# A change to a kernel

A Trainium2 kernel in Tile for eight cores. Each change is traced through the code before it is run; then its result is given, and at the end why.

## The inputs

From the reference program:

~~~python
kernel_name = 'mk_prb_d1_jaxref_r8_148c53'
~~~

The reference program's inputs, by name, type and shape, before any split over the cores:

~~~text
L0_attn_x: bfloat16 [8, 256, 256]
L0_attn_w_qkv: bfloat16 [768, 256]
L0_attn_b_qkv: bfloat16 [768]
L0_attn_w_o: bfloat16 [256, 256]
L0_attn_b_o: bfloat16 [256]
L0_ffn_gate_w: bfloat16 [64, 256]
L0_ffn_w_gate_up: bfloat16 [64, 352, 256]
L0_ffn_w_down: bfloat16 [64, 256, 176]
L0_ffn_ws_gate_up: bfloat16 [704, 256]
L0_ffn_ws_down: bfloat16 [256, 352]
~~~

## The kernel

This version passes the check below.

~~~python
import concourse.bass as bass
from concourse import mybir
from concourse.libnrt import PhysicalAddress, get_dma_mask_from_physical, logical_to_physical_core_id
BF = mybir.dt.bfloat16
F32 = mybir.dt.float32
ALU = mybir.AluOpType
AF = mybir.ActivationFunctionType
ET = mybir.EngineType
GROUPS = [list(range(8))]
C = 48
NSL = 8 * C
BIG = 3.0e38
def input_shard_spec():
    ax = ("core_a", "core_b", "hbm")
    return {
        "L0_attn_x": (ax, None, None),
    }
def kernel(tc, ins, outs):
    Kern(tc, ins, outs[0]).run()
class Kern:
    def __init__(self, tc, ins, out):
        self.tc, self.nc, self.ins, self.out = tc, tc.nc, ins, out
    def f(self):
        return self.ps.tile([128, 512], F32, name="psb", tag="b")
    plan = ""
    def bank(self):
        w, self.plan = self.plan[:1] or "t", self.plan[1:]
        return w
    def b(self):
        w = self.bank()
        if w == "a":
            return self.accf.bitcast(BF)
        if w == "s":
            return self.ps.tile([128, 1024], BF, name="psh", tag="b")
        return self.pt.tile([128, 1024], BF, name="ptb", tag="t")
    def ft(self):
        w = self.bank()
        if w == "a":
            return self.accf
        if w == "s":
            return self.f()
        return self.pt.tile([128, 512], F32, name="ptf", tag="t")
    def warm(self, n):
        for _ in range(n):
            self.nc.tensor.matmul(self.accf, self.ones[:], self.wz[:], start=True, stop=True)
    def cp(self, eng, o, i):
        if eng is self.nc.scalar:
            eng.copy(o, i)
        else:
            eng.tensor_copy(o, i)
    def tile(self, shape, dt, name):
        return self.sb.tile(shape, dt, name=name)
    def loads(self):
        nc, ins, tile = self.nc, self.ins, self.tile
        S, A = nc.sync, nc.scalar
        self.x = tile([128, 2, 256], BF, "x")
        S.dma_start(out=self.x[:], in_=ins["L0_attn_x"].rearrange("o (t p) f -> p (o t) f", p=128))
        self.gw = tile([64, 256], BF, "gw")
        S.dma_start(out=self.gw[:], in_=ins["L0_ffn_gate_w"][:, :])
        self.wqkv = tile([128, 6, 256], BF, "wqkv")
        wq = ins["L0_attn_w_qkv"].rearrange("(t p) f -> p t f", p=128)
        S.dma_start(out=self.wqkv[:], in_=wq)
        bq = ins["L0_attn_b_qkv"]
        self.bqk16 = tile([128, 4], BF, "bqk16")
        self.wgu = ins["L0_ffn_w_gate_up"].rearrange("e (u r) f -> r e u f", u=2)
        self.wd = ins["L0_ffn_w_down"].rearrange("e (p i) f -> p e i f", i=2)
        self.wguA = tile([112, 8, 2, 256], BF, "wguA")
        self.wguB = tile([128, 8, 256], BF, "wguB")
        self.wdn = tile([128, 8, 2, 176], BF, "wdn")
        S.dma_start(out=self.bqk16[:], in_=bq[0:512].rearrange("(t p) -> p t", p=128))
        base = S.partition_id() * 8
        for ep in range(4):
            self.load_pair(base, ep)
            if ep == 0:
                self.bv = tile([128, 256], BF, "bv")
                S.dma_start(out=self.bv[:], in_=bq[512:768].rearrange("(o f) -> o f", o=1).broadcast_to([128, 256]))
            if ep == 1:
                self.wo = tile([128, 2, 256], BF, "wo")
                S.dma_start(out=self.wo[:], in_=ins["L0_attn_w_o"].rearrange("(p i) f -> p i f", i=2))
        self.wsg = tile([128, 6, 256], BF, "wsg")
        wsg = ins["L0_ffn_ws_gate_up"]
        S.dma_start(out=self.wsg[:, 0:5], in_=wsg[0:640].rearrange("(t p) f -> p t f", p=128))
        S.dma_start(out=self.wsg[:, 5], in_=wsg[576:704])
        self.wsd = tile([128, 2, 352], BF, "wsd")
        S.dma_start(out=self.wsd[:], in_=ins["L0_ffn_ws_down"].rearrange("(p i) f -> p i f", i=2))
        self.bo = tile([128, 256], BF, "bo")
        S.dma_start(out=self.bo[:], in_=ins["L0_attn_b_o"].rearrange("(o f) -> o f", o=1).broadcast_to([128, 256]))
    def load_pair(self, base, ep):
        S = self.nc.sync
        e2 = slice(2 * ep, 2 * ep + 2)
        src = bass.ds(base + 2 * ep, 2)
        for u in range(2):
            S.dma_start(out=self.wguA[:, e2, u], in_=self.wgu[0:112, src, u])
        for u in range(2):
            S.dma_start(out=self.wguB[64 * u:64 * u + 64, e2], in_=self.wgu[112:176, src, u])
        S.dma_start(out=self.wdn[:, e2], in_=self.wd[:, src])
    def consts(self):
        nc, tile = self.nc, self.tile
        P, V = nc.gpsimd, nc.vector
        self.ones = tile([128, 128], BF, "ones")
        V.memset(self.ones[:], 1.0)
        self.scre = tile([128, 2], F32, "scre")
        V.memset(self.scre[:], 0.0)
        self.nc.scalar.activation(self.scre[:], self.scre[:], AF.Exp)
        self.wz = tile([128, 512], BF, "wz")
        V.memset(self.wz[:], 0.0)
        self.mhalf = tile([128, 2], F32, "mhalf")
        V.memset(self.mhalf[:], -0.5)
        self.Lx = tile([128, 2, 66], F32, "Lx")
        V.memset(self.Lx[:, :, 64:66], BIG)
        self.vaug = tile([128, 2, 16, 17], BF, "vaug")
        V.memset(self.vaug[:, :, :, 16:17], 1.0)
        self.ident = tile([128, 128], BF, "ident")
        P.affine_select(out=self.ident[:], in_=self.ones[:], compare_op=ALU.is_equal, fill=0.0, base=0,
                        pattern=[[-1, 128]], channel_multiplier=1)
        self.pidx = tile([128, 2], mybir.dt.int32, "pidx")
        P.iota(self.pidx[:], pattern=[[16, 2]], base=0, channel_multiplier=1)
        self.cvi = tile([128, 2], mybir.dt.int32, "cvi")
        P.iota(self.cvi[:], pattern=[[128, 2]], base=0, channel_multiplier=1)
        self.tri = tile([128, 128], BF, "tri")
        P.affine_select(out=self.tri[:], in_=self.ones[:], compare_op=ALU.is_gt, fill=0.0, base=0,
                        pattern=[[1, 128]], channel_multiplier=-1)
        self.iota = tile([128, 32, 8], BF, "iota")
        P.iota(self.iota[:], pattern=[[1, 32], [0, 8]], base=-64, channel_multiplier=0,
               allow_small_or_imprecise_dtypes=True)
    def consts2(self):
        nc, tile = self.nc, self.tile
        P = nc.gpsimd
        self.thr = tile([128, 3, 64], F32, "thr")
        P.memset(self.thr[:, 0:2], 32.0)
        P.memset(self.thr[:, 2], float(C))
        self.cv = tile([128, 2, 256], BF, "cv")
        P.memset(self.cv[:], -64.0)
        self.at = tile([128, 2, 16, 16], BF, "at")
        P.memset(self.at[:], 0.0)
        self.a1 = [tile([128, C, 8], BF, "a1_%d" % i) for i in range(3)]
        for a1 in self.a1:
            P.memset(a1[0:64], 0.0)
    def parity(self):
        V, tile = self.nc.vector, self.tile
        pm = tile([128, 2], mybir.dt.int32, "pmi")
        V.tensor_scalar(pm[:], self.pidx[:], 16, None, ALU.bitwise_and)
        self.par = tile([128, 2], F32, "par")
        V.tensor_scalar(self.cvi[:], self.cvi[:], 3, None, ALU.arith_shift_right)
        self.cvf = tile([128, 2], F32, "cvf")
        V.tensor_copy(self.cvf[:], self.cvi[:])
        V.tensor_scalar(self.par[:], pm[:], 1.0 / 16.0, None, ALU.mult)
    def logits(self):
        nc, tile = self.nc, self.tile
        V, A, P, T = nc.vector, nc.scalar, nc.gpsimd, nc.tensor
        p1, p2 = self.b(), self.b()
        for h in range(2):
            for t in range(2):
                T.transpose(p1[:, h * 256 + t * 128:h * 256 + t * 128 + 128], self.x[:, t, h * 128:h * 128 + 128],
                            self.ident[:])
        for h in range(2):
            T.transpose(p2[:, h * 64:h * 64 + 64], self.gw[:, h * 128:h * 128 + 128], self.ident[0:64, 0:64])
        xg = tile([128, 512], BF, "xg")
        gwT = tile([128, 2, 64], BF, "gwT")
        A.copy(xg[:], p1[:, 0:512])
        V.tensor_copy(gwT[:].rearrange("p a b -> p (a b)"), p2[:, 0:128])
        self.stats_b()
        gT = [gwT[:, h] for h in range(2)]
        self.pl = pl = self.f()
        self.pg = self.f()
        self.warm(1)
        for h in range(2):
            T.matmul(self.pg[:, 0:64], self.ones[:], gT[h], start=(h == 0), stop=(h == 1))
        for t in range(2):
            for h in range(2):
                T.matmul(pl[:, t * 64:t * 64 + 64], xg[:, h * 256 + t * 128:h * 256 + t * 128 + 128], gT[h],
                         start=(h == 0), stop=(h == 1))
    def stats(self):
        nc, tile = self.nc, self.tile
        V, P = nc.vector, nc.gpsimd
        st6 = tile([128, 2, 6], F32, "st6")
        self.mv = mv = tile([128, 2, 2], F32, "mv")
        for t in range(2):
            V.bn_stats(st6[:, t], self.x[:, t])
        for t in range(2):
            V.bn_aggr(mv[:, t], st6[:, t])
    def stats_b(self):
        nc, tile, mv = self.nc, self.tile, self.mv
        V, P = nc.vector, nc.gpsimd
        var2 = tile([128, 2], F32, "var2")
        V.tensor_scalar(var2[:], mv[:, :, 1], 1e-5, None, ALU.add)
        self.nm = nm = tile([128, 2], F32, "nm")
        V.tensor_scalar(nm[:], mv[:, :, 0], -1.0, None, ALU.mult)
        self.rstd = rstd = tile([128, 2], F32, "rstd")
        P.tensor_tensor(rstd[:], var2[:], self.mhalf[:], ALU.pow)
    def topk(self):
        nc, tile = self.nc, self.tile
        V, A, pl, nm = nc.vector, nc.scalar, self.pl, self.nm
        sg = tile([128, 64], F32, "sgs")
        V.tensor_copy(sg[:], self.pg[:, 0:64])
        v8 = tile([128, 2, 8], F32, "v8")
        for t in range(2):
            V.scalar_tensor_tensor(self.Lx[:, t, 0:64], sg[:], nm[:, t:t + 1], pl[:, t * 64:t * 64 + 64], ALU.mult, ALU.add)
        for t in range(2):
            V.max(v8[:, t], self.Lx[:, t, 0:64])
        V.memset(v8[:, :, 6:8], BIG)
        rep = tile([128, 2, 66], F32, "rep")
        for t in range(2):
            V.match_replace(rep[:, t], v8[:, t], self.Lx[:, t], -BIG)
        self.M = M = tile([128, 2, 64], BF, "M")
        V.tensor_tensor(M[:], rep[:, :, 0:64], self.Lx[:, :, 0:64], ALU.not_equal)
        Mn = self.Mn = tile([128, 64], BF, "Mn")
        V.tensor_scalar(Mn[:], M[:, 1], -1.0, None, ALU.mult)
        self.nb = nb = tile([128, 2], F32, "nb")
        V.scalar_tensor_tensor(nb[:], v8[:, :, 0], -1.0, self.rstd[:], ALU.mult, ALU.mult)
        self.xn = xn = tile([128, 2, 256], BF, "xn")
        for t in range(2):
            nc.gpsimd.tensor_scalar(xn[:, t], self.x[:, t], nm[:, t:t + 1], self.rstd[:, t:t + 1], ALU.add, ALU.mult)
    def positions(self):
        nc, tile = self.nc, self.tile
        V, T, M = nc.vector, nc.tensor, self.M
        self.pp = pp = self.f()
        T.matmul(pp[:, 0:128], self.tri[:], M[:].rearrange("p t e -> p (t e)"), start=True, stop=True)
        T.matmul(pp[:, 128:256], self.ones[:], M[:].rearrange("p t e -> p (t e)"), start=True, stop=True)
        for t in range(2):
            T.matmul(pp[:, 256:320], self.ones[:], M[:, t], start=(t == 0), stop=(t == 1))
        Mn = self.Mn
        self.posm = posm = tile([128, 2, 8, 8], BF, "posm")
        for t in range(2):
            V.scalar_tensor_tensor(posm[:, t].rearrange("p j d -> p d j"),
                                   pp[:, t * 64:t * 64 + 64].rearrange("p (d j) -> p d j", d=8),
                                   (-64.0, 33.0)[t], (M[:, 0], Mn[:])[t].rearrange("p (d j) -> p d j", d=8),
                                   ALU.add, ALU.mult)
        self.S = tile([128, 2, 8, 32, 8], BF, "S")
    def onehot(self, jp):
        js = slice(2 * jp, 2 * jp + 2)
        for t in range(2):
            self.nc.vector.tensor_tensor(self.S[:, t, js], self.posm[:, t, js].unsqueeze(2).broadcast_to([128, 2, 32, 8]),
                                         self.iota[:].unsqueeze(1).broadcast_to([128, 2, 32, 8]), ALU.is_equal)
    def overflow(self):
        V, tile = self.nc.vector, self.tile
        self.over = tile([128, 3, 64], F32, "over")
        V.tensor_tensor(self.over[:], self.pp[:, 128:320].rearrange("p (a b) -> p a b", a=3), self.thr[:], ALU.is_gt)
        self.ovft = tile([128, 1], F32, "ovft")
        self.ovf = self.ovft[:]
    def exps(self):
        A, tile = self.nc.scalar, self.tile
        self.E = tile([128, 2, 64], F32, "E")
        self.Z = tile([128, 2], F32, "Z")
        for t in range(2):
            A.activation(self.E[:, t], self.Lx[:, t, 0:64], AF.Exp, bias=self.nb[:, t:t + 1], scale=self.rstd[:, t:t + 1],
                         accum_out=self.Z[:, t:t + 1])
    def weights(self):
        V, tile = self.nc.vector, self.tile
        over = self.over
        sm = tile([128, 2], F32, "sm")
        self.EM = EM = tile([128, 2, 64], F32, "EM")
        for t in range(2):
            V.scalar_tensor_tensor(EM[:, t], self.E[:, t], 0.0, self.M[:, t], ALU.add, ALU.mult, accum_out=sm[:, t:t + 1])
        V.reduce_max(self.ovf, over[:].rearrange("p a b -> p (a b)"), axis=mybir.AxisListType.X)
        den = tile([128, 2], F32, "den")
        V.scalar_tensor_tensor(den[:], self.Z[:], 1e-20, sm[:], ALU.mult, ALU.add)
        self.rden = tile([128, 2], F32, "rden")
        ok = tile([128, 1], F32, "ok")
        V.tensor_scalar(ok[:], self.ovf, -1.0, 1.0, ALU.mult, ALU.add)
        V.reciprocal(self.rden[:], den[:])
        self.rok = tile([128, 2], F32, "rok")
        V.tensor_scalar(self.rok[:], self.rden[:], ok[:, 0:1], None, ALU.mult)
    def weights_b(self):
        V, tile, EM, rok = self.nc.vector, self.tile, self.EM, self.rok
        self.W = tile([128, 2, 8, 8], BF, "W")
        for t in range(2):
            V.tensor_scalar(self.W[:, t].rearrange("p j d -> p d j"), EM[:, t].rearrange("p (d j) -> p d j", d=8),
                            rok[:, t:t + 1], None, ALU.mult)
    def gather(self, jp, engs, units=(0, 1, 2, 3), warm=0, pool=None):
        T = self.nc.tensor
        for u in units:
            jj, h = u // 2, u % 2
            j = 2 * jp + jj
            pg = (pool or self.f)()
            if u == 0:
                self.warm(warm)
            for t in range(2):
                T.matmul(pg[:, t * 128:t * 128 + 256], self.xn[:, t, h * 128:h * 128 + 128],
                         self.S[:, t, j].rearrange("p c d -> p (c d)"), start=(t == 0), stop=(t == 1),
                         skip_group_check=True)
            self.cp(engs[u], self.xs[:, jp, :, h, jj, :].rearrange("p d c -> p c d"),
                    pg[:, 0:NSL].rearrange("p (c d) -> p c d", c=C))
    def send_x(self, jp):
        cc = self.cc
        inc = cc.remote_dma_broadcast_einops(
            self.xr[:, jp].rearrange("p r h j c -> p r (h j c)"), self.xs[:, jp].rearrange("p d h j c -> p d (h j c)"),
            remote_sem=cc.sems[jp], rearrange="R p S f -> S p R f")
        cc.wait_inc(cc.sems[jp], inc, acquire=[self.xr[:, jp]])
    def slots_by_row(self):
        T, V, S = self.nc.tensor, self.nc.vector, self.nc.sync
        p1 = self.b()
        for w, src in enumerate((self.posm, self.W)):
            T.transpose(p1[:, w * 128:w * 128 + 128], src[:].rearrange("p t j d -> p (t j d)"), self.ident[:])
        pw = self.tile([128, 2, 128], BF, "pw")
        V.tensor_copy(pw[:], p1[:, 0:256].rearrange("p (a b) -> p a b", a=2))
        scr = self.dr.tile([8, 16, 256], BF, name="scr")
        S.dma_start(out=scr[:].rearrange("d a f -> a d f"), in_=pw[:].rearrange("p w m -> p (w m)"))
        self.PW = self.tile([128, 2, 8, 2, 128], BF, "PW")
        S.dma_start(out=self.PW[:].rearrange("p t j w m -> p (t j w m)"),
                    in_=scr[:].rearrange("d a f -> d (a f)").unsqueeze(0).broadcast_to([16, 8, 4096]))
    def comb(self, j, eng=None):
        V, P = self.nc.vector, eng or self.nc.gpsimd
        ge = self.tile([128, 2, 2, 128], BF, "ge%d" % j)
        V.tensor_tensor(ge[:], self.PW[:, :, j, 0].unsqueeze(1).broadcast_to([128, 2, 2, 128]),
                        self.cv[:].rearrange("p k (t m) -> p k t m", t=2), ALU.is_equal)
        P.tensor_tensor(self.G[:, j], ge[:], self.PW[:, :, j, 1].unsqueeze(1).broadcast_to([128, 2, 2, 128]), ALU.mult)
    def acc_of(self, t):
        return (self.acc[:, t].rearrange("p a b -> p (a b)"), self.acc2)[t == 1 and self.acc2 is not None]
    acc2 = None
    def scatter(self, j, ts=(0, 1), start=False):
        T = self.nc.tensor
        for t in ts:
            for k in range(2):
                T.matmul(self.acc_of(t), self.G[:, j, k, t], self.yr[:, j, t + k],
                         start=start and k == 0, stop=(j == 7 and k == 1), skip_group_check=True)
    def qkv_w(self, part):
        T, V = self.nc.tensor, self.nc.vector
        if part == 0:
            self.wqkT = self.tile([128, 2, 512], BF, "wqkT")
            self.wvT = self.tile([128, 2, 256], BF, "wvT")
            p1 = self.b()
            for h in range(2):
                for e in range(4):
                    T.transpose(p1[:, h * 512 + e * 128:h * 512 + e * 128 + 128], self.wqkv[:, e, h * 128:h * 128 + 128],
                                self.ident[:])
            self.nc.scalar.copy(self.wqkT[:].rearrange("p a b -> p (a b)"), p1[:])
        else:
            p1 = self.b()
            for h in range(2):
                for e in range(2):
                    T.transpose(p1[:, h * 256 + e * 128:h * 256 + e * 128 + 128],
                                self.wqkv[:, 4 + e, h * 128:h * 128 + 128], self.ident[:])
            self.nc.scalar.copy(self.wvT[:].rearrange("p a b -> p (a b)"), p1[:, 0:512])
    def xn_t(self):
        T, V = self.nc.tensor, self.nc.vector
        p1 = self.b()
        for h in range(2):
            for t in range(2):
                T.transpose(p1[:, h * 256 + t * 128:h * 256 + t * 128 + 128], self.xn[:, t, h * 128:h * 128 + 128],
                            self.ident[:])
        self.xnT = self.tile([128, 2, 256], BF, "xnT")
        self.nc.scalar.copy(self.xnT[:], p1[:, 0:512].rearrange("p (a b) -> p a b", a=2))
    def qk_prep(self):
        P = self.nc.gpsimd
        self.bqk = self.tile([128, 4], F32, "bqk")
        P.tensor_copy(self.bqk[:], self.bqk16[:])
        self.bqm = self.tile([128, 2, 2], F32, "bqm")
        for par in range(2):
            P.tensor_scalar(self.bqm[:, par], self.bqk[:, 0:2], self.par[:, 1 - par:2 - par], None, ALU.mult)
        self.qT = self.tile([128, 2, 2, 256], BF, "qT")
        self.kT = self.tile([128, 2, 256], BF, "kT")
    def qk(self, g, engs):
        T, A, V = self.nc.tensor, self.nc.scalar, self.nc.vector
        pq = self.f()
        for w in range(2):
            c0 = w * 256 + g * 128
            for h in range(2):
                T.matmul(pq[:, w * 256:w * 256 + 256], self.wqkT[:, h, c0:c0 + 128], self.xnT[:, h],
                         start=(h == 0), stop=(h == 1))
        if engs[0] is A:
            A.activation(self.kT[:, g], pq[:, 256:512], AF.Identity, bias=self.bqk[:, 2 + g:3 + g])
        else:
            V.tensor_scalar(self.kT[:, g], pq[:, 256:512], self.bqk[:, 2 + g:3 + g], None, ALU.add)
        for par in range(2):
            if engs[1 + par] is A:
                A.activation(self.qT[:, par, g], pq[:, 0:256], AF.Identity, bias=self.bqm[:, par, g:g + 1],
                             scale=self.par[:, 1 - par:2 - par])
            else:
                V.tensor_scalar(self.qT[:, par, g], pq[:, 0:256], self.bqk[:, g:g + 1], self.par[:, 1 - par:2 - par],
                                ALU.add, ALU.mult)
    def vproj(self):
        T, V = self.nc.tensor, self.nc.vector
        for t in range(2):
            pv = self.f()
            for h in range(2):
                T.matmul(pv[:, 0:256], self.xnT[:, h, t * 128:t * 128 + 128], self.wvT[:, h], start=(h == 0), stop=(h == 1))
            V.tensor_tensor(self.vaug[:, t, :, 0:16], pv[:, 0:256].rearrange("p (g d) -> p g d", d=16),
                            self.bv[:].rearrange("p (g d) -> p g d", d=16), ALU.add)
    def scores(self, g, par):
        T, A = self.nc.tensor, self.nc.scalar
        if g == 0 and par == 0:
            self.probs = self.tile([128, 16, 2, 256], BF, "probs")
        sps = [self.f() for _ in range(4)]
        for k in range(2):
            for i in range(4):
                r = slice(32 * i, 32 * i + 32)
                T.matmul(sps[i][:, k * 256:k * 256 + 256], self.kT[r, g, k * 128:k * 128 + 128], self.qT[r, par, g, :],
                         start=True, stop=True)
        for i in range(4):
            A.activation(self.probs[:, 8 * g + 2 * i + par].rearrange("p k q -> p (k q)"), sps[i][:], AF.Exp, scale=0.25)
    def pv(self, g, pool=None):
        T, V = self.nc.tensor, self.nc.vector
        if g == 0:
            self.good = self.tile([128, 2, 16], mybir.dt.int32, "good")
            self.ngood = self.tile([128, 2], F32, "ngood")
        po = (pool or self.f)()
        for q in range(2):
            for i in range(8):
                c0 = q * 136 + i * 17
                for k in range(2):
                    T.matmul(po[:, c0:c0 + 17], self.probs[:, 8 * g + i, k, q * 128:q * 128 + 128],
                             self.vaug[:, k, 8 * g + i], start=(k == 0), stop=(k == 1))
        pov = po[:, 0:272].rearrange("p (q g d) -> p q g d", q=2, d=17)
        z = pov[:, :, :, 16]
        good = self.good[:, :, 8 * g:8 * g + 8]
        lo = self.wk.tile([128, 2, 8], F32, name="lo")
        V.tensor_scalar(lo[:], z, 1e-30, None, ALU.is_ge)
        V.scalar_tensor_tensor(good, z, 1e30, lo[:], ALU.is_le, ALU.mult, accum_out=self.ngood[:, g:g + 1])
        rec = self.wk.tile([128, 2, 8], F32, name="rec")
        V.reciprocal(rec[:], z)
        atr = self.wk.tile([128, 2, 8, 16], BF, name="atr")
        V.tensor_tensor(atr[:], pov[:, :, :, 0:16], rec[:].unsqueeze(3).broadcast_to([128, 2, 8, 16]), ALU.mult)
        V.copy_predicated(self.at[:, :, 8 * g:8 * g + 8], good.unsqueeze(3).broadcast_to([128, 2, 8, 16]), atr[:])
    def flag_a(self):
        V = self.nc.vector
        self.fb8 = self.tile([128, 1], BF, "flagb")
        fs = self.tile([128, 1], F32, "flags")
        V.reduce_sum(fs[:], self.ngood[:], axis=mybir.AxisListType.X)
        V.scalar_tensor_tensor(self.fb8[:], fs[:], 32.0, self.ovf, ALU.is_lt, ALU.max)
    def flag_b(self):
        V, T = self.nc.vector, self.nc.tensor
        pf = self.f()
        T.matmul(pf[:, 0:1], self.ones[:], self.fb8[:], start=True, stop=True)
        self.fi = self.tile([128, 1], mybir.dt.int32, "flagi")
        V.tensor_scalar(self.fi[:], pf[:, 0:1], 1.0, None, ALU.min)
    def flag_c(self):
        self.reg = self.nc.values_load(self.fi[0:1, 0:1], min_val=0, max_val=1)
    def fallback(self):
        tc, nc = self.tc, self.nc
        T, V, A, S = nc.tensor, nc.vector, nc.scalar, nc.sync
        wk, tile = self.fb, self.tile
        ats = tile([128, 2, 16, 16], BF, "ats")
        qs = tile([128, 2, 256], BF, "qs")
        V.tensor_tensor(qs[:], self.qT[:, 0], self.qT[:, 1], ALU.add)
        hi = tile([128, 8], mybir.dt.int32, "hi")
        nc.gpsimd.iota(hi[:], pattern=[[-16, 8]], base=0, channel_multiplier=1)
        hm = tile([128, 8], F32, "hm")
        V.tensor_scalar(hi[:], hi[:], 4, None, ALU.arith_shift_right)
        V.tensor_scalar(hm[:], hi[:], 0.0, None, ALU.is_equal)
        with tc.For_i(0, 2) as g:
            with tc.For_i(0, 8) as h:
                mc = wk.tile([128, 1], F32, name="fmc")
                V.tensor_copy(mc[:], hm[:, bass.ds(h, 1)])
                for q in range(2):
                    qh = wk.tile([128, 128], BF, name="fqh")
                    V.tensor_scalar(qh[:], qs[:, bass.ds(g, 1), q * 128:q * 128 + 128], mc[:, 0:1], None, ALU.mult)
                    ss = self.f()
                    T.matmul(ss[:, 0:256], qh[:], self.kT[:, bass.ds(g, 1), :], start=True, stop=True)
                    mx = wk.tile([128, 1], F32, name="fmx")
                    V.reduce_max(mx[:], ss[:, 0:256], axis=mybir.AxisListType.X)
                    V.tensor_scalar(mx[:], mx[:], -0.25, None, ALU.mult)
                    pr = wk.tile([128, 256], BF, name="fpr")
                    A.activation(pr[:], ss[:, 0:256], AF.Exp, scale=0.25, bias=mx[:, 0:1])
                    pp = self.b()
                    for k in range(2):
                        T.transpose(pp[:, k * 128:k * 128 + 128], pr[:, k * 128:k * 128 + 128], self.ident[:])
                    pT = wk.tile([128, 256], BF, name="fpT")
                    V.tensor_copy(pT[:], pp[:, 0:256])
                    po = self.f()
                    for k in range(2):
                        T.matmul(po[:, 0:17], pT[:, k * 128:k * 128 + 128], self.vaug[:, k, bass.ds(g * 8 + h, 1)],
                                 start=(k == 0), stop=(k == 1))
                    rc = wk.tile([128, 1], F32, name="frc")
                    V.reciprocal(rc[:], po[:, 16:17])
                    V.tensor_scalar(ats[:, q, bass.ds(g * 8 + h, 1)], po[:, 0:16], rc[:, 0:1], None, ALU.mult)
        badm = tile([128, 2, 16], mybir.dt.int32, "badm")
        V.tensor_scalar(badm[:], self.good[:], 0.0, None, ALU.is_equal)
        atz = tile([128, 2, 16, 16], BF, "atz")
        V.memset(atz[:], 0.0)
        V.copy_predicated(atz[:], badm[:].unsqueeze(3).broadcast_to([128, 2, 16, 16]), ats[:])
        atT = tile([128, 2, 256], BF, "fatT")
        p1 = self.b()
        for k in range(2):
            for q in range(2):
                T.transpose(p1[:, k * 256 + q * 128:k * 256 + q * 128 + 128],
                            atz[:, q].rearrange("p g d -> p (g d)")[:, k * 128:k * 128 + 128], self.ident[:])
        V.tensor_copy(atT[:], p1[:, 0:512].rearrange("p (a b) -> p a b", a=2))
        for t in range(2):
            py = self.f()
            for k in range(2):
                T.matmul(py[:, 0:256], atT[:, k, t * 128:t * 128 + 128], self.woT[:, k], start=(k == 0), stop=(k == 1))
            ex = self.extra[:, t].rearrange("p a b -> p (a b)")
            V.tensor_tensor(ex, ex, py[:, 0:256], ALU.add)
        Wd = tile([128, 2, 64], F32, "Wd")
        rd = tile([128, 2], F32, "rd")
        V.tensor_scalar(rd[:], self.rden[:], self.ovf, None, ALU.mult)
        for t in range(2):
            V.tensor_scalar(Wd[:, t], self.EM[:, t], rd[:, t:t + 1], None, ALU.mult)
        with tc.For_i(0, 64) as e:
            wA = wk.tile([112, 2, 256], BF, name="fwA")
            wB = wk.tile([128, 256], BF, name="fwB")
            wD = wk.tile([128, 2, 176], BF, name="fwD")
            for u in range(2):
                S.dma_start(out=wA[:, u], in_=self.wgu[0:112, bass.ds(e, 1), u])
                S.dma_start(out=wB[64 * u:64 * u + 64], in_=self.wgu[112:176, bass.ds(e, 1), u])
            S.dma_start(out=wD[:], in_=self.wd[:, bass.ds(e, 1)])
            gT = wk.tile([128, 2, 352], BF, name="fgT")
            dT = wk.tile([128, 2, 256], BF, name="fdT")
            self.w_trans(wA[:], wB[:], wD[:], gT[:].rearrange("p a b -> p (a b)"), dT[:].rearrange("p a b -> p (a b)"), V, V)
            wc = wk.tile([128, 2, 1], F32, name="fwc")
            V.tensor_copy(wc[:], Wd[:, :, bass.ds(e, 1)])
            pgs = [self.f() for _ in range(3)]
            for m in range(3):
                c0, n = 112 * m, 112 if m < 2 else 128
                for h in range(2):
                    T.matmul(pgs[m][0:n, 0:256], gT[:, h, c0:c0 + n], self.xnT[:, h], start=(h == 0), stop=(h == 1))
            s0 = wk.tile([128, 256], BF, name="fs0")
            s1 = wk.tile([128, 256], BF, name="fs1")
            a0 = wk.tile([128, 256], BF, name="fa0")
            a1 = wk.tile([128, 256], BF, name="fa1")
            A.activation(s0[0:112], pgs[0][0:112, 0:256], AF.Silu)
            A.activation(s1[64:128], pgs[2][0:64, 0:256], AF.Silu)
            V.memset(a1[0:64], 0.0)
            V.tensor_tensor(a0[0:112], s0[0:112], pgs[1][0:112, 0:256], ALU.mult)
            V.tensor_tensor(a1[64:128], s1[64:128], pgs[2][64:128, 0:256], ALU.mult)
            for t in range(2):
                py = self.f()
                T.matmul(py[:, 0:256], a0[0:112, t * 128:t * 128 + 128], dT[0:112, 0], start=True, stop=False)
                T.matmul(py[:, 0:256], a1[:, t * 128:t * 128 + 128], dT[:, 1], start=False, stop=True)
                ex = self.extra[:, t].rearrange("p a b -> p (a b)")
                V.scalar_tensor_tensor(ex, py[:, 0:256], wc[:, t, 0:1], ex, ALU.mult, ALU.add)
    def wo_t(self):
        T, V = self.nc.tensor, self.nc.vector
        self.woT = self.tile([128, 2, 256], BF, "woT")
        p1 = self.b()
        for k in range(2):
            for o in range(2):
                T.transpose(p1[:, k * 256 + o * 128:k * 256 + o * 128 + 128], self.wo[:, o, k * 128:k * 128 + 128], self.ident[:])
        V.tensor_copy(self.woT[:], p1[:, 0:512].rearrange("p (a b) -> p a b", a=2))
    def at_t(self, eng):
        T = self.nc.tensor
        self.atT = self.tile([128, 2, 256], BF, "atT")
        p1 = self.b()
        for k in range(2):
            for q in range(2):
                T.transpose(p1[:, k * 256 + q * 128:k * 256 + q * 128 + 128],
                            self.at[:, q].rearrange("p g d -> p (g d)")[:, k * 128:k * 128 + 128], self.ident[:])
        self.cp(eng, self.atT[:], p1[:, 0:512].rearrange("p (a b) -> p a b", a=2))
    def attn_b(self, k):
        T = self.nc.tensor
        for t in range(2):
            T.matmul(self.acc[:, t].rearrange("p a b -> p (a b)"), self.atT[:, k, t * 128:t * 128 + 128], self.woT[:, k],
                     start=(t == 0 and k == 0), stop=False, skip_group_check=True)
    def w_trans(self, wA, wB, wD, oG, oD, ea, eb, warm=0):
        T = self.nc.tensor
        p1 = self.b()
        self.warm(warm)
        for h in range(2):
            for u in range(2):
                T.transpose(p1[:, h * 352 + u * 112:h * 352 + u * 112 + 112], wA[:, u, h * 128:h * 128 + 128],
                            self.ident[0:112, 0:112])
            T.transpose(p1[:, h * 352 + 224:h * 352 + 352], wB[:, h * 128:h * 128 + 128], self.ident[:])
        self.cp(ea, oG, p1[:, 0:704])
        p1 = self.b()
        for k in range(2):
            for i in range(2):
                T.transpose(p1[:, k * 256 + i * 128:k * 256 + i * 128 + 128], wD[:, i, 48 * k:48 * k + 128], self.ident[:])
        self.cp(eb, oD, p1[:, 0:512])
    def exp_w(self, e, ea, eb, warm=0):
        self.w_trans(self.wguA[:, e], self.wguB[:, e], self.wdn[:, e], self.wguT[:, e].rearrange("p a b -> p (a b)"),
                     self.wdT[:, e].rearrange("p a b -> p (a b)"), ea, eb, warm)
    def shared_w(self, h, eng, eng2=None):
        T, V = self.nc.tensor, self.nc.vector
        if h == 0:
            self.wsgT = self.tile([128, 2, 704], BF, "wsgT")
            self.wsdT = self.tile([128, 3, 256], BF, "wsdT")
        p1 = self.b()
        if h < 2:
            for e in range(6):
                c0 = 128 * e if e < 5 else 576
                T.transpose(p1[:, c0:c0 + 128], self.wsg[:, e, h * 128:h * 128 + 128], self.ident[:])
            self.cp(eng, self.wsgT[:, h], p1[:, 0:704])
        else:
            for m in range(3):
                n = 128 if m < 2 else 96
                for i in range(2):
                    T.transpose(p1[0:n, m * 256 + i * 128:m * 256 + i * 128 + 128], self.wsd[:, i, m * 128:m * 128 + n],
                                self.ident[:])
            self.cp(eng, self.wsdT[:, 0:2], p1[:, 0:512].rearrange("p (a b) -> p a b", a=2))
            self.cp(eng2, self.wsdT[0:96, 2], p1[0:96, 512:768])
    def shared(self, m):
        T, V, A = self.nc.tensor, self.nc.vector, self.nc.scalar
        if m == 0:
            self.acts = self.tile([128, 3, 256], BF, "acts")
        n = 128 if m < 2 else 96
        pm = self.f()
        for u in range(2):
            for h in range(2):
                c0 = u * 352 + m * 128
                T.matmul(pm[0:n, u * 256:u * 256 + 256], self.wsgT[:, h, c0:c0 + n], self.xnT[:, h],
                         start=(h == 0), stop=(h == 1))
        sil = self.wk.tile([128, NSL], BF, name="sil")
        A.activation(sil[0:n, 0:256], pm[0:n, 0:256], AF.Silu)
        V.tensor_tensor(self.acts[0:n, m], sil[0:n, 0:256], pm[0:n, 256:512], ALU.mult)
    def shared_b(self, t):
        T, acts = self.nc.tensor, self.acts
        for m in range(3):
            n = 128 if m < 2 else 96
            T.matmul(self.acc_of(t), acts[0:n, m, t * 128:t * 128 + 128], self.wsdT[0:n, m],
                     start=False, stop=False, skip_group_check=True)
    def expert(self, j, order=(0, 2, 1)):
        T, V, A = self.nc.tensor, self.nc.vector, self.nc.scalar
        jp, jj = j // 2, j % 2
        pgs = [self.f() for _ in range(3)]
        for m in order:
            c0, n = 112 * m, 112 if m < 2 else 128
            for h in range(2):
                T.matmul(pgs[m][0:n, 0:NSL], self.wguT[:, j, h, c0:c0 + n], self.xr[:, jp, :, h, jj, :],
                         start=(h == 0), stop=(h == 1))
        wk = self.wk
        s0 = wk.tile([128, NSL], BF, name="sil")
        s1 = wk.tile([128, NSL], BF, name="sil1")
        a0 = wk.tile([128, C, 8], BF, name="a0")
        a1 = self.a1[j % 3]
        A.activation(s0[0:112], pgs[0][0:112, 0:NSL], AF.Silu)
        A.activation(s1[64:128], pgs[2][0:64, 0:NSL], AF.Silu)
        return s0, s1, a0, a1, pgs
    def act(self, st):
        V = self.nc.vector
        s0, s1, a0, a1, pgs = st
        V.tensor_tensor(a0[0:112], s0[0:112].rearrange("p (r c) -> p c r", r=8),
                        pgs[1][0:112, 0:NSL].rearrange("p (r c) -> p c r", r=8), ALU.mult)
        V.tensor_tensor(a1[64:128], s1[64:128].rearrange("p (r c) -> p c r", r=8),
                        pgs[2][64:128, 0:NSL].rearrange("p (r c) -> p c r", r=8), ALU.mult)
        return a0, a1
    def down(self, j, a, engs=None, pool=None):
        cc = self.cc
        T, V, A = self.nc.tensor, self.nc.vector, self.nc.scalar
        a0f = a[0][:].rearrange("p c r -> p (c r)")
        a1f = a[1][:].rearrange("p c r -> p (c r)")
        engs = engs or (A, V)
        for k0, n, eng in ((0, 2, engs[0]), (2, 1, engs[1])):
            py = (pool or self.f)()
            for k in range(k0, k0 + n):
                o = py[:, (k - k0) * 256:(k - k0) * 256 + 256]
                T.matmul(o, a0f[0:112, k * 128:k * 128 + 128], self.wdT[0:112, j, 0], start=True, stop=False)
                T.matmul(o, a1f[:, k * 128:k * 128 + 128], self.wdT[:, j, 1], start=False, stop=True)
            self.cp(eng, self.ys[:, j, k0:k0 + n].rearrange("p a b -> p (a b)"), py[:, 0:n * 256])
        inc = cc.remote_dma_broadcast_einops(
            self.yr[:, j].rearrange("p k h -> p (k h)"), self.ys[:, j].rearrange("p k h -> p (k h)"),
            remote_sem=cc.sems[4 + j], rearrange="R (c S) f -> S (c R) f", sizes={"c": 16})
        cc.wait_inc(cc.sems[4 + j], inc, acquire=[self.yr[:, j]])
    def slot_ids(self):
        for k in range(2):
            self.nc.gpsimd.tensor_scalar(self.cv[:, k], self.cv[:, k], self.cvf[:, k:k + 1], None, ALU.add)
    def to_rank0(self, out, dst, src, sem):
        cc = self.cc
        for arm in self.tc.SwitchCoreId([ET.Pool, ET.SP]):
            me = arm.logical % 8
            chip = [logical_to_physical_core_id(arm.logical - me + r, arm.node_id_4) for r in range(8)]
            to = PhysicalAddress.from_phys(chip[0], node_id=arm.node_id_4)
            cc.remote_dma(dst[:, me], src, remote_sem=sem, pid=to.pnc, routing_id=to.rid,
                          dma_engine_mask=get_dma_mask_from_physical(chip[me], chip[0]))
            if me == 0:
                cc.wait_inc(sem, sum(get_dma_mask_from_physical(c, chip[0]).bit_count() for c in chip), acquire=[dst])
                self.nc.sync.dma_start(out=out, in_=dst)
    def extra_init(self):
        for t in range(2):
            self.nc.gpsimd.tensor_tensor(self.extra[:, t], self.x[:, t].rearrange("p (q i) -> p i q", i=2),
                                         self.bo[:].rearrange("p (q i) -> p i q", i=2), ALU.add)
    def run(self):
        from contextlib import ExitStack
        tc, nc, tile = self.tc, self.nc, self.tile
        V, A, P, T = nc.vector, nc.scalar, nc.gpsimd, nc.tensor
        PS = bass.MemoryType.PSUM
        order = {ET.PE, ET.DVE, ET.Activation, ET.Pool}
        with ExitStack() as st:
            self.sb = st.enter_context(tc.tile_pool(name="sb", bufs=1))
            self.wk = st.enter_context(tc.tile_pool(name="wk", bufs=3))
            self.fb = st.enter_context(tc.tile_pool(name="fb", bufs=1))
            self.dr = st.enter_context(tc.tile_pool(name="dr", bufs=1, space=bass.MemoryType.DRAM))
            self.pt = st.enter_context(tc.tile_pool(name="pt", bufs=2, space=PS))
            self.xs = tile([128, 4, 8, 2, 2, C], BF, "xs")
            self.xr = tile([128, 4, 8, 2, 2, C], BF, "xr")
            self.ys = tile([128, 8, 3, 256], BF, "ys")
            self.yr = tile([128, 8, 3, 256], BF, "yr")
            fin = [tile([128, 256], BF, "fin%d" % t) for t in range(2)]
            every = [tile([128, 8, 256], BF, "every%d" % t) for t in range(2)]
            self.wguT = tile([128, 8, 2, 352], BF, "wguT")
            self.wdT = tile([128, 8, 2, 256], BF, "wdT")
            self.G = tile([128, 8, 2, 2, 128], BF, "G")
            self.extra = tile([128, 2, 2, 128], F32, "extra")
            self.cc = cc = st.enter_context(tc.collective(
                replica_groups=GROUPS, sems=14, shared_outs=[self.xr[:], self.yr[:], every[0][:], every[1][:]]))
            self.ps = st.enter_context(tc.tile_pool(name="ps", bufs=5, space=PS))
            self.pa = st.enter_context(tc.tile_pool(name="pa", bufs=1, space=PS))
            self.acc = self.pa.tile([128, 2, 2, 128], F32, name="acc")
            self.accf = self.acc[:].rearrange("p a b c -> p (a b c)")
            with tc.manual_schedule(engines=order):
                self.loads()
                self.consts()
                self.parity()
                self.stats()
                self.warm(4)
                self.logits()
                self.topk()
                self.qk_prep()
                self.qkv_w(0)
                self.warm(2)
                self.consts2()
                self.positions()
                self.xn_t()
                self.warm(1)
                self.onehot(0)
                self.onehot(1)
                self.exps()
                self.gather(0, (V, A, V, A))
                self.send_x(0)
                self.exp_w(0, V, A)
                self.overflow()
                self.gather(1, (V, A, V, A))
                self.send_x(1)
                A.activation(self.scre[:], self.scre[:], AF.Silu)
                self.exp_w(1, V, V)
                self.qk(0, (V, V, V))
                e0 = self.expert(0)
                self.onehot(2)
                a0 = self.act(e0)
                e1 = self.expert(1)
                self.qkv_w(1)
                self.qk(1, (A, A, A))
                self.exp_w(2, V, V)
                a1 = self.act(e1)
                self.down(0, a0)
                self.vproj()
                self.gather(2, (V, A, V, A))
                self.send_x(2)
                e2 = self.expert(2)
                self.onehot(3)
                a2 = self.act(e2)
                self.down(1, a1)
                self.exp_w(3, V, A)
                self.gather(3, (V, A, V, A))
                self.send_x(3)
                e3 = self.expert(3)
                self.plan = "ta" "tt" "a" "tt" "at" "ta" "t" "ta" "t" "t" "a" "t" "ta" "a" "t"
                self.weights()
                a3 = self.act(e3)
                self.down(2, a2, (V, V), self.ft)
                self.scores(0, 0)
                self.weights_b()
                self.exp_w(4, V, V)
                self.slots_by_row()
                self.scores(0, 1)
                self.exp_w(5, V, V)
                self.slot_ids()
                self.extra_init()
                self.down(3, a3, (V, V), self.ft)
                self.scores(1, 0)
                self.exp_w(6, V, V)
                self.pv(0, self.ft)
                self.scores(1, 1)
                self.exp_w(7, V, V)
                self.wo_t()
                e4 = self.expert(4, (0, 1, 2))
                self.shared_w(0, V)
                a4 = self.act(e4)
                self.shared_w(1, V)
                self.pv(1, self.ft)
                e5 = self.expert(5, (0, 1, 2))
                self.down(4, a4, None, self.ft)
                a5 = self.act(e5)
                e6 = self.expert(6, (0, 1, 2))
                self.shared_w(2, A, A)
                self.at_t(V)
                self.comb(1)
                self.comb(0, V)
                self.comb(2)
                self.down(5, a5, None, self.ft)
                self.attn_b(0)
                self.attn_b(1)
                self.comb(3)
                self.scatter(0)
                a6 = self.act(e6)
                self.comb(4, V)
                self.flag_a()
                e7 = self.expert(7, (0, 1, 2))
                self.scatter(1)
                self.comb(5)
                self.down(6, a6, None, self.ft)
                a7 = self.act(e7)
                self.comb(6)
                self.shared(0)
                self.scatter(2)
                self.comb(7)
                self.shared(1)
                self.down(7, a7, (A, V), self.ft)
                self.scatter(3)
                V.tensor_tensor(self.extra[:, 1], self.acc[:, 1], self.extra[:, 1], ALU.add)
                self.flag_b()
                self.shared(2)
                self.acc2 = self.f()[:, 0:256]
                self.scatter(4, (0,))
                self.flag_c()
            with tc.If(self.reg > 0):
                self.fallback()
            with tc.manual_schedule(engines=order):
                o = self.out.rearrange("b (t p) f -> t p b f", p=128)
                for t in range(2):
                    if t == 0:
                        for j in (5, 6, 7):
                            self.scatter(j, (0,))
                    else:
                        for j in (4, 5, 6, 7):
                            self.scatter(j, (1,), start=(j == 4))
                    self.shared_b(t)
                    a = (self.acc[:, 0], self.acc2.rearrange("p (a b) -> p a b", a=2))[t]
                    V.tensor_tensor(fin[t][:].rearrange("p (q i) -> p i q", i=2), a, self.extra[:, t], ALU.add)
                    self.to_rank0(o[t], every[t][:], fin[t][:], cc.sems[12 + t])
~~~

## The check

Each version is built for the chip and then run in the instruction-level simulator with its race detector on. The run must end, and the outputs must be finite and agree with the reference within bounds. A version can fail by a data race, a semaphore race, a deadlock, NaN or inf, wrong values, a read of memory that it has not written, or a refusal by the build. The simulator fills memory that was never written with NaN and refuses most reads of bytes that still belong to an earlier tile. Tile gives a tile its slot at its first write; tiles of one tag take their slots in the order in which the code first writes them, while other ready work may be reordered; a deadlock over slots is found when the kernel is built.

## Change 1, to the kernel above

~~~diff
--- before.py
+++ after.py
@@ -262,7 +262,7 @@
         self.rok = tile([128, 2], F32, "rok")
         V.tensor_scalar(self.rok[:], self.rden[:], ok[:, 0:1], None, ALU.mult)
     def weights_b(self):
-        V, tile, EM, rok = self.nc.vector, self.tile, self.EM, self.rok
+        V, tile, EM, rok = self.nc.gpsimd, self.tile, self.EM, self.rok
         self.W = tile([128, 2, 8, 8], BF, "W")
         for t in range(2):
             V.tensor_scalar(self.W[:, t].rearrange("p j d -> p d j"), EM[:, t].rearrange("p (d j) -> p d j", d=8),
@@ -299,12 +299,12 @@
         self.PW = self.tile([128, 2, 8, 2, 128], BF, "PW")
         S.dma_start(out=self.PW[:].rearrange("p t j w m -> p (t j w m)"),
                     in_=scr[:].rearrange("d a f -> d (a f)").unsqueeze(0).broadcast_to([16, 8, 4096]))
-    def comb(self, j, eng=None):
-        V, P = self.nc.vector, eng or self.nc.gpsimd
+    def comb(self, j, engs="VP"):
+        E, M = (dict(V=self.nc.vector, P=self.nc.gpsimd)[e] for e in engs)
         ge = self.tile([128, 2, 2, 128], BF, "ge%d" % j)
-        V.tensor_tensor(ge[:], self.PW[:, :, j, 0].unsqueeze(1).broadcast_to([128, 2, 2, 128]),
+        E.tensor_tensor(ge[:], self.PW[:, :, j, 0].unsqueeze(1).broadcast_to([128, 2, 2, 128]),
                         self.cv[:].rearrange("p k (t m) -> p k t m", t=2), ALU.is_equal)
-        P.tensor_tensor(self.G[:, j], ge[:], self.PW[:, :, j, 1].unsqueeze(1).broadcast_to([128, 2, 2, 128]), ALU.mult)
+        M.tensor_tensor(self.G[:, j], ge[:], self.PW[:, :, j, 1].unsqueeze(1).broadcast_to([128, 2, 2, 128]), ALU.mult)
     def acc_of(self, t):
         return (self.acc[:, t].rearrange("p a b -> p (a b)"), self.acc2)[t == 1 and self.acc2 is not None]
     acc2 = None
@@ -331,7 +331,7 @@
                 for e in range(2):
                     T.transpose(p1[:, h * 256 + e * 128:h * 256 + e * 128 + 128],
                                 self.wqkv[:, 4 + e, h * 128:h * 128 + 128], self.ident[:])
-            self.nc.scalar.copy(self.wvT[:].rearrange("p a b -> p (a b)"), p1[:, 0:512])
+            self.pvw = p1
     def xn_t(self):
         T, V = self.nc.tensor, self.nc.vector
         p1 = self.b()
@@ -697,13 +697,14 @@
                 self.topk()
                 self.qk_prep()
                 self.qkv_w(0)
-                self.warm(2)
+                self.plan = "a" "t"
+                self.qkv_w(1)
                 self.consts2()
                 self.positions()
                 self.xn_t()
-                self.warm(1)
                 self.onehot(0)
                 self.onehot(1)
+                A.copy(self.wvT[:].rearrange("p a b -> p (a b)"), self.pvw[:, 0:512])
                 self.exps()
                 self.gather(0, (V, A, V, A))
                 self.send_x(0)
@@ -718,7 +719,6 @@
                 self.onehot(2)
                 a0 = self.act(e0)
                 e1 = self.expert(1)
-                self.qkv_w(1)
                 self.qk(1, (A, A, A))
                 self.exp_w(2, V, V)
                 a1 = self.act(e1)
@@ -764,8 +764,6 @@
                 e6 = self.expert(6, (0, 1, 2))
                 self.shared_w(2, A, A)
                 self.at_t(V)
-                self.comb(1)
-                self.comb(0, V)
                 self.comb(2)
                 self.down(5, a5, None, self.ft)
                 self.attn_b(0)
@@ -773,7 +771,7 @@
                 self.comb(3)
                 self.scatter(0)
                 a6 = self.act(e6)
-                self.comb(4, V)
+                self.comb(4, "VV")
                 self.flag_a()
                 e7 = self.expert(7, (0, 1, 2))
                 self.scatter(1)
~~~

### Trace

1. The hunks in order.
   - `weights_b`: its two `tensor_scalar` writes into `self.W` go from the vector engine to gpsimd. Operands are `EM`, `rok` and `W`, all SBUF.
   - `comb`: the signature becomes `engs="VP"`. The compare runs on `E`, the multiply on `M`. Buffers are `ge%d`, `G[:, j]`, `PW`, `cv`.
   - `qkv_w` part 1: the scalar copy into `wvT` is replaced by `self.pvw = p1`.
   - `run`, early: `warm(2)` and `warm(1)` go. `self.plan = "a" "t"`, then `qkv_w(1)`, come after `qkv_w(0)`. An `A.copy` from `pvw` into `wvT` lands after `onehot(1)`.
   - `run`, middle: the old `qkv_w(1)` call goes.
   - `run`, late: `comb(1)` and `comb(0, V)` go.
   - `run`, late: `comb(4, V)` becomes `comb(4, "VV")`.

2. `weights_b` on gpsimd. Is the form legal there? The input `EM[:, t]` is F32 `[128, 8, 8]` as a rearranged view, the scalar `rok[:, t:t + 1]` is F32 `[128, 1]`, and the output is BF. All are SBUF tiles from `self.tile`, so the ban on gpsimd touching PSUM does not arise. The kernel already issues `nc.gpsimd.tensor_scalar(xn[:, t], ... nm[:, t:t + 1], self.rstd[:, t:t + 1], ...)` with per-partition scalars and a BF output. `EM` and `rok` are written in `weights()` on vector, an earlier call, and the reader is `slots_by_row`, a later call that transposes `self.W` on the tensor engine. Tile derives those cross-engine waits from the accesses. `M`, used as a mask in `EM`, is untouched.

3. Can the move into the Pool queue form a cycle? `W` feeds `pw`, `scr`, `PW` and the combs. The calls before it in program order (`send_x`, `down(2)`) depend on `xs`, `ys` and their sources, none of which is `W` or `PW`. No earlier item waits for a later one, so no cycle is visible in the printed lines.

4. `qkv_w(1)` in its new place. `self.plan` is "at". `bank()` returns "a" for this call, so `p1 = self.accf.bitcast(BF)`. `accf` is 512 F32, so 1024 BF. The transposes write columns h*256 + e*128: 0, 128, 256, 384, ending at 512, in range. The next `b()` is in `xn_t` and takes "t". After that the plan is empty, so `exp_w(0)` and its successors get the default "t", as they did before.

5. Is `accf` overwritten before the `A.copy` reads it? Tensor work between: `positions` uses `self.f()`, tag b of pool `ps`; `xn_t` uses tag t of `pt`. Both `warm` calls in that span are removed. `gather(0, ...)` has `warm=0`, so `range(0)` gives no matmul. The next writer of `accf` is far later, with the second plan string, and Tile orders it after the read since it is the same tile. The earlier writers are `warm(4)` and the `warm(1)` in `logits`, on the same engine and earlier. Does the bank keep has_written bits that could make the transposes accumulate? The Trainium skill's PSUM page says a transpose of 1- or 2-byte elements never accumulates and overwrites, so stale zeros from the warm matmuls do not enter.

6. `wvT` is allocated by `self.tile` in part 0, which ran before. Its only write is the moved copy, columns 0:512, into a `[128, 2, 256]` view of 512 columns. `vproj` reads it well afterwards. The input `wqkv[:, 4 + e]` comes from the same DMA that `qkv_w(0)` already needs. The name `pvw` is set before it is read. This place closes.

7. `comb` call forms. Default "VP" yields the vector compare and gpsimd multiply, as the old default did. "VV" yields vector for both, which is what `comb(4, V)` gave. A leftover call with an engine object would break the iteration `for e in engs`; the two such calls were `comb(0, V)`, removed, and `comb(4, V)`, rewritten. The local name `M` in `comb` shadows nothing used there.

8. The removed combs: who writes `G[:, 0]` and `G[:, 1]` now? The only writer of `G` in the class is the multiply in `comb`, into `self.G[:, j]`. The calls left in `run` are `comb(2)`, `comb(3)`, `comb(4, "VV")`, `comb(5)`, `comb(6)`, `comb(7)`. Could the diff re-add j = 0 and 1 elsewhere? The added lines in `run` are the plan line, `qkv_w(1)`, the `A.copy` and `comb(4, "VV")`. The hunk headers agree: offset +1 after the early hunk, 0 after the next, -2 after the two deletions, so no unseen insertion sits between. No memset covers `G` either: `consts2` clears `thr`, `cv`, `at` and `a1` only.

9. Does anything read them? `self.scatter(0)` stays, after `comb(3)`. Its first trip is t=0, k=0: `T.matmul(self.acc_of(0), self.G[:, 0, 0, 0], self.yr[:, 0, 0], ...)`. That stationary operand is 128 x 128 BF never written. All four trips of `scatter(0)` and all four of `scatter(1)` read such blocks. A middle call, `scatter(2)`, reads written data, as does the last, `scatter(7)`.

10. Might the bytes hold something from an earlier tile? `G` belongs to pool `sb` with `bufs=1` and its own name, and its slot as a whole is claimed at the first write, by `comb(2)`, before `scatter(0)`. So Tile sees a placed tile and has a slot address; the region for j = 0, 1 is simply unwritten and filled with NaN. The products would enter `acc`, be added to `extra[:, 1]`, and reach `fin`. No condition skips these calls.

11. Weighing. The engine moves and the `accf` reuse close. The unwritten read in `scatter(0)` happens on every core and every schedule, with no dependence on timing. The first event is the read of unwritten `G[:, 0]`; NaN in `acc` and the outputs would only follow from it. The forecast is a failure by reading memory that was never written, with NaN as the nearest alternative label.

Verdict before the run: it reads memory that it has not written, or goes out of bounds (chance of passing: 2 in 100).

### Result

The version read memory that it had not written, or went out of bounds.

~~~text
concourse.bass_interp.WorkerFailure: Worker process crashed during simulation: 2 (exit code 1), 3 (exit code 1), 4 (exit code 1), 5 (exit code 1), 6 (exit code 1), 7 (exit code 1), 8 (exit code 1)
Worker 2 raised RuntimeError: Attempt to read data for sbuf tensor G_118 (id: 16) accessed memory that's uninitialized
(The other workers' errors are in this exception's `raised`, and on stderr.)
~~~

## Trying a fix

Steps 8 and 9 found it: the message's tensor `G_118` is `self.G`, whose blocks 0 and 1 lost their only writers, while `scatter(0)` and `scatter(1)` still read them. The repair restores both combs, in the new call form, ahead of `scatter(0)`.

~~~diff
--- before.py
+++ after.py
@@ -765,4 +765,6 @@
                 self.shared_w(2, A, A)
                 self.at_t(V)
+                self.comb(1)
+                self.comb(0, "VV")
                 self.comb(2)
                 self.down(5, a5, None, self.ft)
~~~

All eight blocks of `G` are written before their scatters. The restored combs read `PW` and `cv`, both filled earlier, and use the engines that the passing kernel used; each `ge` tile has its own name, so the space total returns to that of the passing kernel. The remaining risk is a second fault in the moved `qkv_w(1)` or in `weights_b` on gpsimd, where the operands and queue orders look sound. Chance of passing: 92 in 100.

The patched version passed the check.

The run confirms that the restored combs end the uninitialized read and that no second fault follows in the simulator; the patched version was not run on a chip. The patch cures the fault by computing blocks 0 and 1 again. It gives up only the removal of the two calls; the new `comb` signature, the gpsimd `weights_b` and the early `qkv_w(1)` stay. No run tested those hunks alone.

## Why change 1 failed

The deciding rule comes from the check's description: a version can fail by a read of memory that it has not written, as the matmuls of `scatter(0)` do here. A slot given to the whole tile by one block's write does not make the other blocks written. Before the change, `comb(1)` and `comb(0, V)` protected these reads. On a chip (not run) the matmul would multiply `yr` by whatever bytes SBUF held and add that to `acc`, so the output would be wrong there too; this follows from the code.

The trace in hindsight. The forecast was right, by the real cause. Step 8 decided it, with the only writer of `G` and the indices left; step 9 found the readers, and its count of four matmuls each for `scatter(0)` and `scatter(1)` holds.

Step 3, on cycles through the Pool queue, rested on printed order without tracing every slot. The failing version was built, which rules out a deadlock over slots, but its run stops at the read of `G` and does not settle the rest. The patched version keeps the gpsimd `weights_b` and the early `qkv_w(1)` and passed, which settles both for the simulator only.

To carry over. When a change removes or moves calls that each fill one slice of a shared tile, check that each index still read is written by a call that comes before the read, here `comb(j)` before `scatter(j)`.
